# A change to a kernel

A Trainium2 kernel in raw Bass for eight cores. Each change is traced through the code before it is run; then its result is given, and at the end why.

## The inputs

From the reference program:

~~~python
kernel_name = 'mk_seq_preln_d1_jaxref_1024_7ed302'
def setup_inputs(seed: int = 0):
    np.random.seed(seed)
    _w = jnp.asarray
    def _L0_attn_setup():
        import jax, jax.numpy as jnp
        import numpy as np
        H = 16
        LN_EPS = 1e-05
        def _layernorm(x, g, b):
            mu = jnp.mean(x, axis=-1, keepdims=True)
            var = jnp.mean(jnp.square(x - mu), axis=-1, keepdims=True)
            return (x - mu) * jax.lax.rsqrt(var + LN_EPS) * g + b
        key = jax.random.key(seed)
        ks = jax.random.split(key, 4)
        B, T, D = (32, 1024, 1024)
        s = 1.0 / np.sqrt(D)
        return {'x': jax.random.normal(ks[0], (B, T, D), dtype=jnp.float32), 'ln_g': jnp.ones((D,), jnp.float32), 'ln_b': jnp.zeros((D,), jnp.float32), 'Wq': jax.random.normal(ks[1], (D, D), dtype=jnp.float32) * s, 'bq': jnp.zeros((D,), jnp.float32), 'Wk': jax.random.normal(ks[2], (D, D), dtype=jnp.float32) * s, 'bk': jnp.zeros((D,), jnp.float32), 'Wv': jax.random.normal(ks[3], (D, D), dtype=jnp.float32) * s, 'bv': jnp.zeros((D,), jnp.float32)}
    _L0_attn_in = _L0_attn_setup()
    def _L0_ffn_setup():
        import jax, jax.numpy as jnp
        import numpy as np
        DIM = 1024
        HIDDEN = 3072
        SCALE = 1.0 / 127.0
        def _dequant(w_int, dtype):
            return w_int.astype(dtype) * jnp.asarray(SCALE, dtype)
        key = jax.random.key(seed)
        k_x, k_g, k_u, k_d = jax.random.split(key, 4)
        x = jax.random.normal(k_x, (4, 2048, DIM), dtype=jnp.float32)
        w_gate = jax.random.randint(k_g, (HIDDEN, DIM), -127, 128, dtype=jnp.int32)
        w_up = jax.random.randint(k_u, (HIDDEN, DIM), -127, 128, dtype=jnp.int32)
        w_down = jax.random.randint(k_d, (DIM, HIDDEN), -127, 128, dtype=jnp.int32)
        return {'x': x, 'w_gate': w_gate, 'w_up': w_up, 'w_down': w_down}
    _L0_ffn_in = _L0_ffn_setup()
    _d = {
        "L0_attn_x": _L0_attn_in["x"],
        "L0_attn_ln_g": _L0_attn_in["ln_g"],
        "L0_attn_ln_b": _L0_attn_in["ln_b"],
        "L0_attn_Wq": _L0_attn_in["Wq"],
        "L0_attn_bq": _L0_attn_in["bq"],
        "L0_attn_Wk": _L0_attn_in["Wk"],
        "L0_attn_bk": _L0_attn_in["bk"],
        "L0_attn_Wv": _L0_attn_in["Wv"],
        "L0_attn_bv": _L0_attn_in["bv"],
        "L0_ffn_w_gate": _L0_ffn_in["w_gate"],
        "L0_ffn_w_up": _L0_ffn_in["w_up"],
        "L0_ffn_w_down": _L0_ffn_in["w_down"],
    }
    _x0 = _d["L0_attn_x"]
    _d["L0_attn_x"] = jax.random.normal(jax.random.fold_in(jax.random.key(seed), 1), (16, 2048, 1024), dtype=_x0.dtype)
    del _x0
    return _d
~~~

## The kernel

This version passes the check below. Parts that the changes do not touch are left out, as marked.

~~~python
import numpy as np
import concourse.bass as bass
import concourse.mybir as mybir
from concourse.bass_utils import run_bass_kernel_spmd
F32 = mybir.dt.float32
BF16 = mybir.dt.bfloat16
I32 = mybir.dt.int32
AF = mybir.ActivationFunctionType
AX = mybir.AxisListType
OP = mybir.AluOpType
NCORES = 8
T = 2048
D = 1024
HID = 3072
NSEQ = 2
TOK = NSEQ * T
NCH = TOK // 128
CPS = T // 128
# ... lines 19 to 27 stand in the diff
    def __init__(self, nc):
        self.nc = nc
        self.queue = {e: [] for e in self.ENGINES}
        self.count = {}
        self.handle = {}
        for name in self.SIGNAL.values():
            self._sem(name)
# ... lines 35 to 43 left out
    def op(self, eng, fn, *after, signal=True):
        if not signal:
            self.queue[eng].append((_flat(after), fn, None, 0))
            return None
        h, tok = self._bump(self.SIGNAL[eng], 1)
        self.queue[eng].append((_flat(after), fn, h, 1))
        return tok
    def dma(self, eng, sem, out, in_, *after):
        h, tok = self._bump("d_" + sem, 16)
        self.queue[eng].append((_flat(after), lambda e: e.dma_start(out=out, in_=in_), h, 16))
        return tok
# ... lines 55 to 72 left out
def _flat(tokens):
    out = []
    for t in tokens:
        if t is None:
# ... lines 77 to 79 left out
        else:
            out.append(t)
    return out
class Slots:
    def __init__(self, n):
        self.n = n
        self.free = [[] for _ in range(n)]
def build():
    nc = bass.Bass("TRN2", target_bir_lowering=False)
    def din(name, shape, dt=F32):
        return nc.dram_tensor(name, shape, dt, kind="ExternalInput").ap()
    def scratch(name, shape, dt):
        return nc.dram_tensor(name, shape, dt, kind="Internal").ap()
    x_in = din("x", [TOK, D])
    g_in = din("ln_g", [128, NDT])
    b_in = din("ln_b", [128, NDT])
    w_in = {w: din("W" + w, [NDT, 128, D]) for w in "qkv"}
# ... lines 97 to 110 stand in the diff
    s_m = scratch("s_m", [NSEQ, D], F32)
    arena = nc.alloc_sbuf_tensor("arena", [128, 207 * KB], mybir.dt.uint8)
    base = nc.lookup_mloc(arena).addr
    def A(name, shape, dt, kb):
        return nc.alloc_sbuf_tensor_at(name, shape, dt, offset=base + int(kb * KB)).ap()
    ident = A("ident_f", [128, 128], F32, 0)
    ones = A("ones", [128, 128], F32, 0.5)
    identb = A("ident_b", [128, 128], BF16, 1)
    st = A("st", [128, NCH, 12], F32, 1.25)
    st3 = A("st3", [128, NCH, 6], F32, 2.75)
# ... lines 121 to 126 left out
    bst = A("bst", [128, 2, 12], F32, 4)
    rq = A("rq", [128, 2, 16], F32, 4.25)
    mrow = A("mrow", [NDT, NSEQ, 128], F32, 4.5)
    att = A("att", [128, NSEQ, NDT, 130], F32, 8)
# ... lines 131 to 145 stand in the diff
    xt = A("xt", [128, 8, 2, NDT, 128], BF16, 128.5)
    x1 = A("x1", [128, 2, D], F32, 160.5)
    wkst = A("wkst", [128, NDT, D], F32, 84.5)
    t1 = A("t1", [128, D], F32, 168.5)
    hl1 = A("hl1", [128, 2, D], BF16, 172.5)
    bk_bc = A("bk_bc", [128, D], F32, 176.5)
    bv_bc = A("bv_bc", [128, D], F32, 180.5)
# ... lines 153 to 174 stand in the diff
    pfree = [[] for _ in range(8)]
    turn = [0]
    def next_bank():
        i = turn[0] % 4
        turn[0] += 1
        return i
    def mm(out, lhsT, rhs, start, stop, *after, signal=False):
        return P.op("tensor", lambda e: e.matmul(out, lhsT, rhs, start=start, stop=stop,
                                                 skip_group_check=True), *after, signal=signal)
    def group(pairs, *after, bank=None):
        i = next_bank() if bank is None else bank
        tok = None
        for n, (lhsT, rhs) in enumerate(pairs):
            last = n == len(pairs) - 1
            tok = mm(pb[i], lhsT, rhs, n == 0, last, *((list(after) + pfree[i]) if n == 0 else ()),
                     signal=last)
        return i, tok
    def dve(fn, *after):
        return P.op("vector", fn, *after)
    def act(fn, *after):
        return P.op("scalar", fn, *after)
    def pool(fn, *after):
        return P.op("gpsimd", fn, *after)
    xs = Slots(4)
    xtok = {}
    def load_x(c, i):
        xtok[c] = P.dma("sync", f"x{i}", xbuf(i), x_in[c * 128:(c + 1) * 128, :], xs.free[i])
    load_x(0, 0)
    c_id = P.dma("gpsimd", "c0", ident, ident_in[:, :])
# ... lines 204 to 208 left out
    def moments(src, dst, i, *after):
        a = dve(lambda e: e.bn_stats(out=bst[:, i, 0:6], in_=src[:, 0:512]), *after, bfree[i])
        b = dve(lambda e: e.bn_stats(out=bst[:, i, 6:12], in_=src[:, 512:1024]))
        g = dve(lambda e: e.bn_aggr(out=dst[:, 0:2],
                                    in_=bst[:, i, :].rearrange("p (g x) -> p g x", x=6)), a, b)
        bfree[i] = [g]
        return g
# ... lines 216 to 229 left out
    tfree = [[], []]
    hlfree = [[], []]
    def normal(src, scale, shift, j, *after):
        t, hl = tbuf[j], hlbuf[j]
        a = act(lambda e: e.activation(out=t, in_=src, func=AF.Identity, bias=shift, scale=scale),
                *after, tfree[j])
        b = dve(lambda e: e.tensor_copy(out=hl[:, 0], in_=t), a, hlfree[j])
        d = dve(lambda e: e.tensor_sub(out=hl[:, 1], in0=t, in1=hl[:, 0]), b)
        tfree[j] = [d]
        return a, d
    def turned(j, ready, dst, *after):
        hl = hlbuf[j]
        out = []
        for v in range(2):
            for k in range(NDT):
                tok = P.op("tensor", lambda e, v=v, k=k: e.transpose(
                    pbb[v][:, k * 128:(k + 1) * 128], hl[:, v, k * 128:(k + 1) * 128], identb),
                    *((ready, c_idb, pfree[6 + v]) if k == 0 else ()), signal=k == NDT - 1)
            flat = dst[:, v].rearrange("p a b -> p (a b)")
            if v == 0:
                m = act(lambda e, flat=flat, v=v: e.copy(flat, pbb[v]), tok, *after)
            else:
                m = dve(lambda e, flat=flat, v=v: e.tensor_copy(out=flat, in_=pbb[v]), tok, *after)
            pfree[6 + v] = [m]
            out.append(m)
        hlfree[j] = [tok]
        return out
# ... lines 257 to 260 left out
    def weight_pair(w, slot, k, buf, ld):
        hi = act(lambda e: e.activation(out=wsl[slot][:, 0, k, :], in_=buf, func=AF.Copy,
                                        scale=g_col[:, k:k + 1]), ld, c_g, wfree[slot])
        lo = dve(lambda e: e.scalar_tensor_tensor(out=wsl[slot][:, 1, k, :], in0=buf,
# ... lines 265 to 276 left out
    def weight_tile(w, slot, k):
        i = nst[0] % 2
        nst[0] += 1
        buf = stage[:, i, :]
# ... lines 281 to 283 left out
        stg.free[i] = [wtok[w][-1]]
    wsum = {}
    wtok = {w: [] for w in "qkv"}
    def bias_row(w, dst, src, banks=(None, None)):
        nonlocal accfree
        ld = P.dma("sync", "brow" + w, dst, src.partition_broadcast(128))
        out = []
        for h in range(2):
            hs = slice(h * 512, (h + 1) * 512)
            i, tok = group([(ones, acc[:, hs])], c_ones, wsum[w], bank=banks[h])
            m = dve(lambda e, i=i, hs=hs: e.tensor_add(out=dst[:, hs], in0=dst[:, hs], in1=pb[i]),
                    tok, ld)
            pfree[i] = [m]
            out.append(m)
        accfree = [tok]
        return out
    def bias_col(w):
        nonlocal accfree
        ld = P.dma("sync", "bqc", bq_in_col, bq_in[:, :])
        i = next_bank()
        for k in range(NDT):
            tok = mm(pb[i][:, k:k + 1], acc[:, k * 128:(k + 1) * 128], ones[:, 0:1], True, True,
                     *((wsum[w], pfree[i]) if k == 0 else ()), signal=k == NDT - 1)
        m = dve(lambda e: e.tensor_add(out=bq_col, in0=bq_in_col, in1=pb[i][:, 0:NDT]), tok, ld)
        pfree[i] = [m]
        accfree = [tok]
        return m
    def project(w, slot, tile, h, *after, bank=None):
        hs = slice(h * 512, (h + 1) * 512)
        pairs = []
        for k in range(NDT):
# ... lines 315 to 327 stand in the diff
    xstore = {}
    xready = {}
    kfree = [[], []]
    kstore = {}
# ... lines 332 to 335 left out
    def prep_a(c):
        sready[c] = stats(c, c % 4)
    def prep_b(c):
        s = st[:, c, :]
        a, nready[c] = normal(xbuf(c % 4), s[:, 7:8], s[:, 9:10], c % 2, sready[c][0])
        xs.free[c % 4] = [a]
    def prep_c(c):
        i = c % 8
        xready[c] = turned(c % 2, nready[c], xt[:, i], xts.free[i])
        xstore[c] = P.dma("gpsimd", f"xst{i}", s_xT[c],
                          xt[:, i].rearrange("p v a b -> p (v a b)"), xready[c])
    def max_done(s):
        out = []
        for h in range(2):
            i = next_bank()
            for j in range(4):
                k = 4 * h + j
                tok = P.op("tensor", lambda e, i=i, j=j, k=k: e.transpose(
                    pb[i][:, j * 128:(j + 1) * 128], kmax[:, s, k * 128:(k + 1) * 128], ident),
                    *((kmtok[s], c_id, pfree[i]) if j == 0 else ()), signal=j == 3)
            m = dve(lambda e, i=i, h=h: e.tensor_reduce(
                out=mcol[:, s, 4 * h:4 * h + 4], in_=pb[i].rearrange("p (a b) -> p a b", b=128),
                axis=AX.X, op=OP.max), tok)
# ... lines 359 to 364 left out
        pfree[i] = [m]
# ... lines 366 to 378 left out
    first = [next_bank(), next_bank()]
    for k in range(NDT):
# ... lines 381 to 385 left out
        for h in range(2):
            for n, (a, b) in enumerate(((0, 0), (0, 1), (1, 0))):
                tok = mm(pb[first[h]], xt[:, 0, a, k, :], wsl[0][:, b, k, h * 512:(h + 1) * 512],
                         k == 0 and n == 0, k == NDT - 1 and n == 2,
                         *((wtok["k"][k], xready[0]) if n == 0 else ()),
                         signal=k == NDT - 1 and n == 2)
# ... lines 392 to 408 left out
    klast = None
    for c in range(NCH):
# ... lines 411 to 416 left out
        ev = []
        for h in range(2):
            hs = slice(h * 512, (h + 1) * 512)
            pi, tok = early[c][h] if c in early else project("k", 0, xt[:, i], h, xready[c])
# ... lines 421 to 426 left out
        xts.free[i] = [tok, xstore[c]]
        klast = tok
# ... lines 429 to 444 left out
    kls = Slots(3)
    for i in range(3):
        kls.free[i] = []
    klk = {}
# ... lines 449 to 452 left out
    ekready = {}
    vready = {}
    attready = {}
    def load_k(c):
        i = c % 3
        klk[c] = P.dma("sync", f"kl{i}", kl[:, i, :], s_k[c * 128:(c + 1) * 128, :], kstore[c], kls.free[i])
# ... lines 459 to 468 left out
        kls.free[i] = [b]
# ... lines 470 to 473 left out
        ekready[c] = (b, estok)
    def attend(c):
        s, j = c // CPS, c % 2
        b0 = 4 + 2 * s
        for p in range(NDT):
            tok = mm(pb[b0 + p // 4][:, (p % 4) * 128:(p % 4 + 1) * 128],
# ... lines 480 to 482 left out
                     signal=p == NDT - 1)
# ... lines 484 to 488 left out
    def sums_done(s):
        nonlocal esfree
        i = next_bank()
        for p in range(NDT):
            tok = mm(pb[i][:, p:p + 1], esum[:, p * 128:(p + 1) * 128], ones[:, 0:1], True, True,
                     *((estok, c_ones, pfree[i]) if p == 0 else ()), signal=p == NDT - 1)
        esfree = [tok]
        r = dve(lambda e: e.reciprocal(out=rk[:, s, :], in_=pb[i][:, 0:NDT]), tok)
        pfree[i] = [r]
        rkready[s] = r
    def attend_done(s, last):
# ... lines 500 to 502 left out
        for n in range(2):
            for q in range(2):
                ps = slice(64 * q, 64 * q + 64)
                m = dve(lambda e, n=n, q=q, ps=ps: e.tensor_tensor(
                    out=att[ps, s, 4 * n:4 * n + 4, 64 * q:64 * q + 64],
                    in0=pb[b0 + n][ps, :].rearrange("p (a b) -> p a b", b=128)[:, :, 64 * q:64 * q + 64],
                    in1=rk[ps, s, 4 * n:4 * n + 4].unsqueeze(2).to_broadcast([64, 4, 64]),
                    op=OP.mult), r, last, c_att)
                out.append(m)
            pfree[b0 + n] = [out[-2], out[-1]]
        attready[s] = out
    for c in range(4):
        load_xt(32 + c, c)
# ... lines 516 to 521 stand in the diff
        if c + 4 < NCH:
            load_xt(32 + c + 4, c + 4)
        if c + 2 < NCH:
            load_k(c + 2)
        ev = []
        for h in range(2):
            hs = slice(h * 512, (h + 1) * 512)
            pi, tok = project("v", 1, xt[:, i], h, xready[c])
            m = dve(lambda e, pi=pi, hs=hs, c=c: e.tensor_add(
                out=vs[:, c % 2, hs], in0=pb[pi], in1=bv_bc[:, hs]), tok, c_bv, vfree[c % 2])
            pfree[pi] = [m]
            ev.append(m)
            if h == 0 and c > 0:
                attend(c - 1)
            if h == 0 and (c + 1) % CPS == 0:
                sums_done(c // CPS)
            if h == 0 and c + 1 < NCH:
                exps(c + 1)
        vready[c] = ev
        xts.free[i] = [tok]
        if 1 <= c <= NDT:
# ... lines 543 to 590 stand in the diff
        src = pb[b][:, 0:130 * m_].rearrange("p (a b) -> p a b", b=130)
        a = dve(lambda e: e.reciprocal(out=r.rearrange("p (a b) -> p a b", b=2), in_=src[:, :, 128:130]), tok)
        m = dve(lambda e: e.tensor_tensor(
            out=yt[:, 384 * n:384 * n + 128 * m_].rearrange("p (a l) -> p a l", l=64),
            in0=src[:, :, 0:128].rearrange("p a (h l) -> p a h l", l=64),
            in1=r.rearrange("p (a b) -> p a b", b=2).unsqueeze(3).to_broadcast([128, m_, 2, 64]),
            op=OP.mult), a, ytfree)
        pfree[b] = [m]
# ... lines 599 to 651 stand in the diff
            pairs = []
            for d in range(NDT):
                for a, v in ((0, 0), (0, 1), (1, 0)):
                    pairs.append((wsl[0][:, a, d, es], xt[:, s0:s0 + 4, v, d, :]))
            pi, tok = group(pairs, wtok["q"][-1], [xready[4 * b + j] for j in range(4)])
            i = nq % 3
            nq += 1
            m = act(lambda e, pi=pi, i=i, k=k: e.activation(out=qs[:, i, :], in_=pb[pi], func=AF.Exp,
                                                            bias=bq_col[:, k:k + 1]), tok, c_bq, qfree[i])
# ... lines 661 to 758 stand in the diff
    return nc
_NC_CACHE = {}
def kernel(**inputs):
    def arr(name, dt=np.float32):
        return np.asarray(inputs[name], dtype=dt)
    x = np.ascontiguousarray(arr("L0_attn_x"))
# ... lines 765 to 767 left out
        _NC_CACHE["main"] = build()
    nc = _NC_CACHE["main"]
    def cols(v):
# ... lines 771 to 779 stand in the diff
        "Wq": wt("L0_attn_Wq"),
        "Wk": wt("L0_attn_Wk"),
        "Wv": wt("L0_attn_Wv"),
# ... lines 783 to 790 stand in the diff
    for c in range(NCORES):
        m = dict(common)
        m["x"] = np.ascontiguousarray(x[c * per:(c + 1) * per].reshape(per * x.shape[1], x.shape[2]))
        in_maps.append(m)
    res = run_bass_kernel_spmd(nc, in_maps, core_ids=list(range(NCORES)))
    out = np.concatenate([np.asarray(r["out"]) for r in res.results], axis=0)
    return out.reshape(B, x.shape[1], x.shape[2])
~~~

## The check

Each version is built for the chip and then run in the instruction-level simulator with its race detector on. The run must end, and the outputs must be finite and agree with the reference within bounds. A version can fail by a data race, a semaphore race, a deadlock, NaN or inf, wrong values, a read of memory that it has not written, or a refusal by the build. The simulator fills memory that was never written with NaN and refuses most reads of bytes that still belong to an earlier tile. The race detector takes semaphore waits and drains, with what follows from them, as order. Queue order serves between TensorE's matmuls and transposes, except in the row-tile case below; on another engine it does not order a compute instruction's write after an earlier compute instruction's read, whatever the distance. It also counts as data races, when nothing orders them, two engines on one PSUM bank and 32-partition quadrant, reads included; two matmuls from different row tiles of one tiling mode into one bank and quadrant; and two Pool instructions in which different Q7 cores both read or both write the same 16 partitions, the cores being counted from each operand's start partition. A wait on an engine's compute instruction covers its earlier compute instructions. Most reads of SBUF or PSUM bytes last written under another tensor's name are refused, padding included.

## Change 1, to the kernel above

~~~diff
--- before.py
+++ after.py
@@ -19,9 +19,22 @@
 NDT = D // 128
 NHC = HID // 128
 NBLK = TOK // 512
+NPAIR = NHC // 2
+NSB = TOK // 1024
 EPS = 1e-5
 QS = 1.0 / 127.0
 KB = 1024
+SEQ = (3, 2, 1, 5, 4, 7, 6)
+BANK = {3: "P", 2: "Q", 1: "R", 5: "P", 4: "Q", 7: "R", 6: "T"}
+ASUM = {1: (11, 22, OP.add), 2: (21, 22, OP.add), 5: (11, 12, OP.add),
+        6: (21, 11, OP.subtract), 7: (12, 22, OP.subtract)}
+BSUM = {1: (11, 22, OP.add), 3: (12, 22, OP.subtract), 4: (21, 11, OP.subtract),
+        6: (11, 12, OP.add), 7: (21, 22, OP.add)}
+APLAIN = {3: 11, 4: 22}
+BPLAIN = {2: 11, 5: 22}
+APLACE = {1: 0, 2: 1, 5: 2, 6: 3, 7: 4, 3: 5, 4: 6}
+BPLACE = {1: 0, 3: 1, 4: 2, 6: 3, 7: 4, 2: 5, 5: 6}
+WBLOCK = {11: 5, 22: 6, 12: 7, 21: 8}
 class Prog:
     ENGINES = ("sync", "gpsimd", "vector", "scalar", "tensor")
     SIGNAL = {"tensor": "te", "vector": "dv", "scalar": "ac", "gpsimd": "po"}
@@ -97,14 +110,15 @@
     bq_in = din("bq", [128, NDT])
     bk_in = din("bk", [D])
     bv_in = din("bv", [D])
-    wgu_in = din("wgu", [NHC, 128, 2 * D], I32)
-    wd_in = din("wd", [128, NHC * D], I32)
+    wgu_in = din("wgu", [NPAIR, 2, 128, 4 * 512], I32)
+    wd_in = din("wd", [NPAIR, 128, 4 * 512], I32)
     ident_in = din("ident", [128, 128])
     out_hbm = nc.dram_tensor("out", [TOK, D], F32, kind="ExternalOutput").ap()
-    s_wgu = scratch("s_wgu", [NHC, 128, 2 * D], BF16)
-    s_wd = scratch("s_wd", [128, NHC * D], BF16)
+    s_wgu = scratch("s_wgu", [NPAIR, 2, 128, 7 * 512], BF16)
+    s_wd = scratch("s_wd", [7, 128, NPAIR, 512], BF16)
     s_xT = scratch("s_xT", [NCH, 128, 2 * D], BF16)
-    s_hT = scratch("s_hT", [NCH, 128, 2 * D], BF16)
+    s_n = scratch("s_n", [NSB, 7, 4, 128, D], BF16)
+    s_g = scratch("s_g", [NCH // 2, 7, 128, NPAIR, 256], BF16)
     s_k = scratch("s_k", [TOK, D], F32)
     s_qT = scratch("s_qT", [NDT, 128, TOK], F32)
     s_h = scratch("s_h", [TOK, D], F32)
@@ -131,15 +145,19 @@
     x0 = A("x0", [128, 2, D], F32, 16.5)
     t0 = A("t0", [128, D], F32, 24.5)
     hl0 = A("hl0", [128, 2, D], BF16, 28.5)
-    ht = A("ht", [128, 2, NDT, 128], BF16, 32.5)
-    qc = A("qc", [128, 2, NDT, 128], F32, 36.5)
-    rb = A("rb", [128, D], F32, 44.5)
-    yt = A("yt", [128, D], F32, 48.5)
     kst = A("kst", [128, 2, D], F32, 32.5)
     kmax = A("kmax", [128, NSEQ, D], F32, 40.5)
     ek = A("ek", [128, 2, D], F32, 32.5)
     vs = A("vs", [128, 2, D], F32, 40.5)
     esum = A("esum", [128, D], F32, 48.5)
+    qc = A("qc", [128, 2, NDT, 128], F32, 24.5)
+    rb = A("rb", [128, D], F32, 32.5)
+    yt = A("yt", [128, D], F32, 36.5)
+    ty = A("ty", [128, D], F32, 40.5)
+    nb = A("nb", [128, 4, 512], F32, 44.5)
+    nsum = A("nsum", [128, 2, 512], F32, 116.5)
+    npr = A("npr", [128, 2, 2, 512], BF16, 120.5)
+    wb = [A(f"wb{i}", [128, 9, 512], BF16, kb) for i, kb in enumerate((160.5, 169.5, 16.5))]
     wsl = [A(f"w{i}", [128, 2, NDT, D], BF16, 52.5 + 32 * i) for i in range(2)]
     stage = A("stage", [128, 2, D], F32, 116.5)
     acc = A("acc", [128, D], F32, 124.5)
@@ -153,22 +171,21 @@
     m_bc = A("m_bc", [128, NSEQ, D], F32, 184.5)
     kl = A("kl", [128, 3, D], F32, 192.5)
     qs = A("qs", [128, 3, 512], F32, 192.5)
-    wd_a = A("wd_a", [128, 16, D], BF16, 52.5)
-    ring = A("ring", [128, 6, 2, NDT, 128], BF16, 84.5)
-    ost = A("ost", [128, 2, 512], F32, 108.5)
-    h1 = A("h1", [128, 2, D], F32, 112.5)
-    h_b = A("h_b", [128, 4, 2, 512], BF16, 120.5)
-    h_a = A("h_a", [128, 16, 2, 512], BF16, 128.5)
-    hx = A("hx", [128, 4, 2, NDT, 128], BF16, 160.5)
-    wd_b = A("wd_b", [128, 8, D], BF16, 176.5)
-    h_c = A("h_c", [128, 4, 2, 512], BF16, 192.5)
-    gt = A("gt", [128, 3, 512], F32, 200.5)
+    nx = [A(f"nx{i}", [128, 4, 2, 4, 128], BF16, 160.5 + 8 * i if i < 4 else 84.5 + 8 * (i - 4))
+          for i in range(7)]
+    ring = [A(f"ring{i}", [128, 7, 4, 128], BF16, kb) for i, kb in enumerate((108.5, 198.5, 52.5, 59.5))]
+    hf = A("hf", [128, 9, 512], F32, 66.5)
+    ho = A("ho", [128, 7, 4, 2, 128], BF16, 128.5)
+    ps = A("ps", [128, 2, 3, 512], F32, 142.5)
+    gt = [A(f"gt{i}", [128, 512], F32, kb) for i, kb in enumerate((124.5, 126.5, 154.5, 156.5))]
+    wdn = [A(f"wdn{i}", [128, NPAIR, 512], BF16, kb)
+           for i, kb in enumerate((16.5, 28.5, 40.5, 160.5, 172.5, 84.5, 96.5))]
+    hring = [A(f"hr{i}", [128, NPAIR, 2, 128], BF16, kb)
+             for i, kb in enumerate((108.5, 198.5, 116.5, 52.5, 58.5, 64.5, 70.5))]
+    h1 = [A(f"h1{i}", [128, 2, D], F32, kb) for i, kb in enumerate((184.5, 76.5))]
+    ost = A("ost", [128, 4, 512], F32, 128.5)
     def xbuf(i):
         return x0[:, i, :] if i < 2 else x1[:, i - 2, :]
-    def hid(hc):
-        return h_a[:, hc] if hc < 16 else (h_b[:, hc - 16] if hc < 20 else h_c[:, hc - 20])
-    def wdown(hc):
-        return wd_a[:, hc] if hc < 16 else wd_b[:, hc - 16]
     pb = [nc.alloc_psum_tensor(f"pb{i}", [128, 512], F32).ap() for i in range(8)]
     pbb = [pb[6 + v].bitcast(BF16) for v in range(2)]
     P = Prog(nc)
@@ -315,13 +332,33 @@
             for a, b in ((0, 0), (0, 1), (1, 0)):
                 pairs.append((tile[:, a, k, :], wsl[slot][:, b, k, hs]))
         return group(pairs, wtok[w][-1], *after, bank=bank)
-    cast = []
-    def cast_piece(n):
-        if n < NHC:
-            cast.append(P.dma("gpsimd", "cast", s_wgu[n], wgu_in[n]))
-        elif n < NHC + 12:
-            s = slice((n - NHC) * 2 * D, (n - NHC + 1) * 2 * D)
-            cast.append(P.dma("gpsimd", "cast", s_wd[:, s], wd_in[:, s]))
+    wbs = Slots(3)
+    wbl = {}
+    wbsum = {}
+    wgu_st = {}
+    wd_st = {}
+    NPIECE = 3 * NPAIR
+    def piece_load(n):
+        i = n % 3
+        src = wgu_in[n // 2, n % 2] if n < 2 * NPAIR else wd_in[n - 2 * NPAIR]
+        wbl[n] = P.dma("gpsimd", f"wb{i}", wb[i][:, 5:9, :].rearrange("p a b -> p (a b)"), src, wbs.free[i])
+    def piece_sum(n):
+        buf = wb[n % 3]
+        sums, place = (ASUM, APLACE) if n < 2 * NPAIR else (BSUM, BPLACE)
+        wbsum[n] = [dve(lambda e, m=m, a=a, b=b, op=op: e.tensor_tensor(
+            out=buf[:, place[m], :], in0=buf[:, WBLOCK[a], :], in1=buf[:, WBLOCK[b], :], op=op),
+            wbl[n], wbs.free[n % 3]) for m, (a, b, op) in sums.items()]
+    def piece_store(n):
+        i = n % 3
+        if n < 2 * NPAIR:
+            t = P.dma("sync", f"wbs{i}", s_wgu[n // 2, n % 2], wb[i][:, 0:7, :].rearrange("p a b -> p (a b)"),
+                      wbsum[n])
+            wgu_st[n] = t
+        else:
+            t = P.dma("sync", f"wbs{i}", s_wd[:, :, n - 2 * NPAIR, :].transpose([1, 0, 2]), wb[i][:, 0:7, :],
+                      wbsum[n])
+            wd_st[n - 2 * NPAIR] = t
+        wbs.free[i] = [t]
     sready = {}
     nready = {}
     xts = Slots(8)
@@ -516,6 +553,9 @@
     for c in range(2):
         load_k(c)
     exps(0)
+    kend = [klast, kfree[0], kfree[1], tfree, hlfree, ev, xs.free]
+    for i in range(3):
+        wbs.free[i] = kend
     c_bq = None
     for c in range(NCH):
         i = c % 8
@@ -543,48 +583,60 @@
             weight_tile("q", 0, c - 1)
         if c == NDT + 1:
             c_bq = bias_col("q")
-        if c % 2 == 0:
-            cast_piece(c)
-            cast_piece(c + 1)
+        for n in ((c, c + 1) if c == 0 else (c + 1,)):
+            piece_load(n)
+        piece_sum(c)
+        if c > 0:
+            piece_store(c - 1)
     attend(NCH - 1)
     vlast = tok
-    cast_piece(32)
-    cast_piece(33)
-    cast_piece(34)
-    cast_piece(35)
+    klast3 = list(kls.free[0]) + list(kls.free[1]) + list(kls.free[2])
+    vend = [vlast, vready[NCH - 1], klast3]
+    piece_store(NCH - 1)
+    for n in range(NCH + 1, NPIECE):
+        piece_load(n)
+    for n in range(NCH, NPIECE):
+        piece_sum(n)
+        piece_store(n)
     qstore = {}
     hstore = {}
-    htstore = {}
     qcs = Slots(2)
     qcl = {}
     rbfree = []
     ytfree = []
-    htfree = []
+    tyfree = []
+    nbfree = []
     rbtok = {}
     yparts = {}
-    hready = {}
-    n3 = {}
-    first_y = [True]
-    def y_load(c):
-        nonlocal rbfree
-        i = c % 2
-        extra = [attready[1], ekready[NCH - 1][1]] if first_y[0] else []
-        first_y[0] = False
-        load_x(c, i)
+    yorder = [8 * b + 4 * h + j for b in range(NSB) for j in range(4) for h in range(2)]
+    ystart = [attready[1], ekready[NCH - 1][1], vend, wbs.free]
+    ysl = {c: n % 2 for n, c in enumerate(yorder)}
+    nstore = {}
+    nbtok = {}
+    nsfree = [[ystart], [ystart]]
+    npfree = [[ystart], [ystart]]
+    nread = []
+    def y_fetch(c):
+        i = ysl[c]
+        extra = ystart if c in yorder[:2] else []
+        xtok[c] = P.dma("sync", f"x{i}", x0[:, i, :], x_in[c * 128:(c + 1) * 128, :], xs.free[i], extra)
         qcl[c] = P.dma("sync", f"qc{i}", qc[:, i], s_qT[:, :, c * 128:(c + 1) * 128].transpose([1, 0, 2]),
                        [qstore[(k, c // 4)] for k in range(NDT)], qcs.free[i], extra)
-        rbtok[c] = act(lambda e: e.activation(out=rb, in_=xbuf(i), func=AF.Identity,
+    def y_base(c):
+        nonlocal rbfree
+        i = ysl[c]
+        rbtok[c] = act(lambda e: e.activation(out=rb, in_=x0[:, i, :], func=AF.Identity,
                                               bias=st[:, c, 8:9], scale=st[:, c, 10:11]),
-                       xtok[c], sready[c], rbfree, extra)
+                       xtok[c], sready[c], rbfree, ystart if c == yorder[0] else [])
         xs.free[i] = [rbtok[c]]
         yparts[c] = []
     def y_part(c, n):
         nonlocal ytfree
-        s, i = c // CPS, c % 2
-        b = 4 + n % 2
-        ps = range(3 * n, min(3 * n + 3, NDT))
-        m_ = len(ps)
-        for j, p in enumerate(ps):
+        s, i = c // CPS, ysl[c]
+        b = 6 + n % 2
+        heads = range(3 * n, min(3 * n + 3, NDT))
+        m_ = len(heads)
+        for j, p in enumerate(heads):
             tok = mm(pb[b][:, j * 130:(j + 1) * 130], qc[:, i, p, :], att[:, s, p, :], j == 0, True,
                      *((qcl[c], attready[s], pfree[b]) if j == 0 else ()), signal=j == m_ - 1)
         r = rq[:, n % 2, 0:2 * m_]
@@ -599,53 +651,128 @@
         yparts[c].append(m)
         if n == 2:
             qcs.free[i] = [tok]
+    ytok = {}
     def y_sum(c):
-        nonlocal ytfree, rbfree
+        nonlocal ytfree
         m = pool(lambda e: e.tensor_add(out=rb, in0=rb, in1=yt), yparts[c], rbtok[c])
         ytfree = [m]
-        hready[c] = m
+        ytok[c] = m
         hstore[c] = P.dma("gpsimd", "hst", s_h[c * 128:(c + 1) * 128, :], rb, m)
+    def y_var(c):
+        s = st3[:, c, :]
+        g = moments(rb, s, ysl[c], ytok[c])
+        ytok[c] = dve(lambda e: e.tensor_scalar_add(out=s[:, 2:3], in0=s[:, 1:2], scalar1=EPS), g)
+    def y_root(c):
+        s = st3[:, c, :]
+        ytok[c] = act(lambda e: e.activation(out=s[:, 3:4], in_=s[:, 2:3], func=AF.Sqrt), ytok[c])
+    def y_scale(c):
+        s = st3[:, c, :]
+        q = dve(lambda e: e.reciprocal(out=s[:, 4:5], in_=s[:, 3:4]), ytok[c])
+        ytok[c] = dve(lambda e: e.tensor_scalar(out=s[:, 5:6], in0=s[:, 4:5], scalar1=s[:, 0:1],
+                                                scalar2=-1.0, op0=OP.mult, op1=OP.mult), q)
     def y_norm(c):
         nonlocal rbfree
         s = st3[:, c, :]
-        g = moments(rb, s, c % 2, hready[c])
-        v = dve(lambda e: e.tensor_scalar_add(out=s[:, 2:3], in0=s[:, 1:2], scalar1=EPS), g)
-        r = act(lambda e: e.activation(out=s[:, 3:4], in_=s[:, 2:3], func=AF.Sqrt), v)
-        q = dve(lambda e: e.reciprocal(out=s[:, 4:5], in_=s[:, 3:4]), r)
-        n = dve(lambda e: e.tensor_scalar(out=s[:, 5:6], in0=s[:, 4:5], scalar1=s[:, 0:1], scalar2=-1.0,
-                                          op0=OP.mult, op1=OP.mult), q)
-        a, n3[c] = normal(rb, s[:, 4:5], s[:, 5:6], 0, n)
+        a = act(lambda e: e.activation(out=ty, in_=rb, func=AF.Identity, bias=s[:, 5:6], scale=s[:, 4:5]),
+                ytok[c], tyfree)
+        ytok[c] = a
         rbfree = [a, hstore[c]]
     def y_turn(c):
-        nonlocal htfree
-        ev = turned(0, n3[c], ht, htfree)
-        htstore[c] = P.dma("gpsimd", "htst", s_hT[c], ht.rearrange("p v a b -> p (v a b)"), ev)
-        htfree = [htstore[c]]
-    def y_steps(c):
-        def four():
-            y_sum(c)
-            y_norm(c)
-        def five():
-            if c + 1 < NCH:
-                y_load(c + 1)
-        return [lambda: y_part(c, 0), lambda: y_part(c, 1), lambda: y_part(c, 2), four, five,
-                lambda: y_turn(c)]
-    qfree = [[klk[NCH - 3 + i]] for i in range(3)]
-    for i in range(3):
-        qfree[i] = list(kls.free[0]) + list(kls.free[1]) + list(kls.free[2])
+        nonlocal tyfree
+        toks = []
+        for h in range(2):
+            for k in range(4):
+                tok = P.op("tensor", lambda e, h=h, k=k: e.transpose(
+                    pb[6 + h][:, k * 128:(k + 1) * 128], ty[:, (4 * h + k) * 128:(4 * h + k + 1) * 128], ident),
+                    *((ytok[c], c_id, pfree[6 + h]) if k == 0 else ()), signal=k == 3)
+            toks.append(tok)
+        tyfree = [tok]
+        ytok[c] = toks
+    def y_blocks(c):
+        half = c % 8 // 4
+        for h in range(2):
+            m = act(lambda e, h=h: e.copy(nb[:, 2 * half + h, :], pb[6 + h]), ytok[c][h], nbfree)
+            pfree[6 + h] = [m]
+            nbtok[(half, h)] = m
+    nblock = {11: 0, 21: 1, 12: 2, 22: 3}
+    def y_product(b, j, n):
+        nonlocal nbfree, nread
+        i = n % 2
+        if n < 7:
+            m = SEQ[n]
+            ready = list(nbtok.values())
+            if m in BSUM:
+                x, y, op = BSUM[m]
+                src = nsum[:, i, :]
+                ready = dve(lambda e: e.tensor_tensor(out=src, in0=nb[:, nblock[x], :],
+                                                      in1=nb[:, nblock[y], :], op=op), ready, nsfree[i])
+            else:
+                src = nb[:, nblock[BPLAIN[m]], :]
+            hi = act(lambda e: e.copy(npr[:, i, 0, :], src), ready, npfree[i])
+            nread.append((src, hi, ready))
+        if n > 0:
+            src, hi, ready = nread.pop(0)
+            k = (n - 1) % 2
+            lo = dve(lambda e: e.tensor_sub(out=npr[:, k, 1, :], in0=src, in1=npr[:, k, 0, :]), hi, ready,
+                     npfree[k])
+            nsfree[k] = [lo, hi]
+            nstore[(b, n - 1, j)] = P.dma("gpsimd", f"npr{k}", s_n[b, n - 1, j],
+                                          npr[:, k].rearrange("p v t -> p (v t)"), lo)
+            npfree[k] = [nstore[(b, n - 1, j)]]
+            nbfree = [lo, hi]
+    def y_steps(b):
+        out = []
+        for n, c in enumerate(yorder[8 * b:8 * b + 8]):
+            g = 8 * b + n
+            nxt = yorder[g + 1] if g + 1 < NCH else None
+            def begin(c=c, nxt=nxt):
+                if nxt is not None:
+                    y_fetch(nxt)
+                y_part(c, 0)
+            def norm(c=c, nxt=nxt):
+                y_norm(c)
+                if nxt is not None:
+                    y_base(nxt)
+            out += [begin, lambda c=c: y_part(c, 1), lambda c=c: y_part(c, 2), lambda c=c: y_sum(c),
+                    lambda c=c: y_var(c), lambda c=c: y_root(c), lambda c=c: y_scale(c), norm,
+                    lambda c=c: y_turn(c), lambda c=c: y_blocks(c)]
+            if n % 2 == 1:
+                out += [lambda j=n // 2, m=m: y_product(b, j, m) for m in range(8)]
+        return out
+    class Steps:
+        def __init__(self, steps, calls):
+            self.steps, self.calls, self.done, self.turn = steps, calls, 0, 0
+        def __call__(self):
+            self.turn += 1
+            upto = min(len(self.steps), len(self.steps) * self.turn // self.calls)
+            while self.done < upto:
+                self.steps[self.done]()
+                self.done += 1
+    rfree = [[vend], [vend], [], []]
+    rld = {}
+    def load_ring(n):
+        i = n % 4
+        k = n % (2 * NPAIR)
+        rld[n] = P.dma("sync", f"ring{i}", ring[i].rearrange("p m a b -> p (m a b)"), s_wgu[k // 2, k % 2],
+                       wgu_st[k], rfree[i])
+    nxfree = [[vend, wbs.free] for _ in range(7)]
+    nxld = {}
+    def load_nx(b, n):
+        nxld[(b, n)] = P.dma("sync", f"nx{n}", nx[n].rearrange("p j v a t -> p j (v a t)"),
+                             s_n[b, n].transpose([1, 0, 2]), [nstore[(b, n, j)] for j in range(4)], nxfree[n])
+    qfree = [[klast3] for _ in range(3)]
     nq = 0
     def load_q_block(b):
         for j in range(4):
             load_xt(64 + 4 * b + j, 4 * b + j)
     load_q_block(0)
     load_q_block(1)
-    steps = []
+    fill = None
     for b in range(NBLK):
-        if b == 4:
-            y_load(0)
-            for c in range(4):
-                f = y_steps(c)
-                steps += [f[0], f[1], f[2], f[3], f[4], None, f[5], None]
+        if b == 2:
+            y_fetch(yorder[0])
+            y_base(yorder[0])
+            fill = Steps(y_steps(0), 44)
         s0 = 4 * (b % 2)
         for k in range(NDT):
             es = slice(k * 128, (k + 1) * 128)
@@ -661,98 +788,210 @@
             pfree[pi] = [m]
             qstore[(k, b)] = P.dma("gpsimd", f"qst{i}", s_qT[k, :, b * 512:(b + 1) * 512], qs[:, i, :], m)
             qfree[i] = [qstore[(k, b)]]
-            if steps:
-                f = steps.pop(0)
-                if f is not None:
-                    f()
+            if fill:
+                fill()
         for j in range(4):
             xts.free[s0 + j] = [tok]
         if b + 2 < NBLK:
             load_q_block(b + 2)
     qlast = tok
-    wlast = cast[-1]
-    rfree = [[vlast] for _ in range(6)]
-    rld = {}
-    def load_ring(n):
-        i = n % 6
-        rld[n] = P.dma("sync", f"ring{i}", ring[:, i].rearrange("p g a b -> p (g a b)"), s_wgu[n % NHC],
-                       wlast, rfree[i])
-    hxfree = []
-    hxld = {}
-    def load_hx(b):
-        hxld[b] = [P.dma("sync", f"hx{j}", hx[:, j].rearrange("p v a b -> p (v a b)"), s_hT[4 * b + j],
-                         htstore[4 * b + j], hxfree) for j in range(4)]
-    for n in range(6):
-        load_ring(n)
-    load_hx(0)
-    steps = [f for c in range(4, NCH) for f in y_steps(c)]
-    wdl = [P.dma("sync", "wda", wd_a.rearrange("p a b -> p (a b)"), s_wd[:, 0:16 * D], wlast, qlast),
-           P.dma("sync", "wdb", wd_b.rearrange("p a b -> p (a b)"), s_wd[:, 16 * D:], wlast)]
+    rfree[2] = [qlast]
+    rfree[3] = [qlast]
+    load_ring(0)
+    load_ring(1)
+    for n in range(7):
+        load_nx(0, n)
+    load_ring(2)
+    load_ring(3)
+    bank6 = [0]
+    psfree = [[qlast, qfree], [qlast, qfree]]
+    nset = [0]
+    def strassen(pairs_of, after_of, use12, use21, use11, use22, step):
+        k = nset[0] % 2
+        nset[0] += 1
+        s3, s2, s1 = ps[:, k, 0, :], ps[:, k, 1, :], ps[:, k, 2, :]
+        free = psfree[k]
+        bank, tok, kept = {}, {}, {}
+        for m in SEQ:
+            r = BANK[m]
+            first = r not in bank
+            if first:
+                bank[r] = bank6[0] % 6
+                bank6[0] += 1
+            i = bank[r]
+            pairs = pairs_of(m)
+            for n, (lhsT, rhs) in enumerate(pairs):
+                last = n == len(pairs) - 1
+                t = mm(pb[i], lhsT, rhs, first and n == 0, last,
+                       *((after_of(m), pfree[i] if first else kept[r]) if n == 0 else ()), signal=last)
+            tok[m] = t
+            if m == 3:
+                kept[r] = act(lambda e, i=i: e.copy(s3, pb[i]), t, free)
+            elif m == 2:
+                kept[r] = act(lambda e, i=i: e.copy(s2, pb[i]), t, free)
+                diff = pool(lambda e: e.tensor_sub(out=s3, in0=s3, in1=s2), kept["P"], kept["Q"])
+            elif m == 1:
+                kept[r] = act(lambda e, i=i: e.copy(s1, pb[i]), t, free)
+                both = pool(lambda e: e.tensor_add(out=s1, in0=s1, in1=s3), kept["R"], diff)
+            elif m == 5:
+                p_read = use12(i, t)
+            elif m == 4:
+                q_read = use21(i, t)
+                a = dve(lambda e, i=i: e.tensor_add(out=s2, in0=pb[i], in1=s3), t, diff)
+                b = dve(lambda e, j=bank["P"]: e.tensor_sub(out=s2, in0=s2, in1=pb[j]), a, tok[5])
+                pfree[bank["P"]] = [p_read, b]
+                pfree[i] = [q_read, a]
+            elif m == 7:
+                c = dve(lambda e, i=i: e.tensor_add(out=s2, in0=pb[i], in1=s2), t, b)
+                pfree[i] = [c]
+                u11 = use11(s2, c)
+            else:
+                c = dve(lambda e, i=i: e.tensor_add(out=s1, in0=pb[i], in1=s1), t, both)
+                pfree[i] = [c]
+                u22 = use22(s1, c)
+            step(m, t)
+        psfree[k] = [u11, u22, a, both]
+    hblock = {11: 0, 12: 1, 21: 2, 22: 3}
+    hffree = [[] for _ in range(9)]
+    hofree = [[] for _ in range(7)]
+    gtfree = [[qfree], [qfree], [qfree], [qfree]]
+    gstore = {}
+    lastmm = [None]
+    wdl = {}
+    hld = {}
+    hrfree = [[] for _ in range(7)]
+    def load_down(n, *after):
+        wdl[n] = P.dma("sync", f"wdn{n}", wdn[n].rearrange("p a b -> p (a b)"),
+                       s_wd[BPLACE[SEQ[n]]].rearrange("p a b -> p (a b)"), list(wd_st.values()), *after)
+    def load_hr(n):
+        j, k = divmod(n, 7)
+        hld[n] = P.dma("sync", f"hr{n % 7}", hring[n % 7].rearrange("p a v t -> p (a v t)"),
+                       s_g[j, k].rearrange("p a b -> p (a b)"),
+                       [gstore[(j // 4, p, k)] for p in range(NPAIR)], hrfree[n % 7])
+    for b in range(NSB):
+        fill = Steps(y_steps(b + 1), 150) if b + 1 < NSB else None
+        if b == NSB - 1:
+            yend = [nsfree, npfree, nbfree, tyfree, ytfree, rbfree, qcs.free, xs.free]
+            for n in range(3):
+                load_down(n, yend)
+            hrfree[2] = yend
+        for p in range(NPAIR):
+            n = (b * NPAIR + p) * 2
+            gtok = {}
+            htok = {}
+            def operands(n):
+                return lambda m: [(ring[n % 4][:, APLACE[m], k, :], nx[SEQ.index(m)][:, :, v, k, :])
+                                  for k in range(4) for v in range(2)]
+            def silu(q, t, src, *after):
+                gtok[q] = act(lambda e: e.activation(out=gt[q], in_=src, func=AF.Silu, scale=QS), t, gtfree[q],
+                              *after)
+                return gtok[q]
+            def gated(q, t, src):
+                htok[q] = dve(lambda e: e.scalar_tensor_tensor(
+                    out=hf[:, q, :], in0=src, scalar=QS, in1=gt[q], op0=OP.mult, op1=OP.mult),
+                    t, gtok[q], hffree[q])
+                gtfree[q] = [htok[q]]
+                return htok[q]
+            def step(m, t):
+                lastmm[0] = t
+                if fill:
+                    fill()
+                if p == NPAIR - 1 and step.u == 1:
+                    nxfree[SEQ.index(m)] = [t]
+                    if b + 1 < NSB:
+                        load_nx(b + 1, SEQ.index(m))
+            for u, use in enumerate((silu, gated)):
+                step.u = u
+                strassen(operands(n + u), lambda m, n=n + u: (rld[n], nxld[(b, SEQ.index(m))]),
+                         lambda i, t: use(2, t, pb[i]), lambda i, t: use(1, t, pb[i]),
+                         lambda src, t: use(0, t, src), lambda src, t: use(3, t, src), step)
+                rfree[(n + u) % 4] = [lastmm[0]]
+                if n + u + 4 < 2 * NPAIR * NSB:
+                    load_ring(n + u + 4)
+            reads = {q: [] for q in range(4)}
+            for k, m in enumerate(SEQ):
+                if m in ASUM:
+                    x, y, op = ASUM[m]
+                    x, y = hblock[x], hblock[y]
+                    q = 4 + list(ASUM).index(m)
+                    src = hf[:, q, :]
+                    ready = pool(lambda e, src=src, x=x, y=y, op=op: e.tensor_tensor(
+                        out=src, in0=hf[:, x, :], in1=hf[:, y, :], op=op), htok[x], htok[y], hffree[q])
+                    reads[x].append(ready)
+                    reads[y].append(ready)
+                else:
+                    q = hblock[APLAIN[m]]
+                    src = hf[:, q, :]
+                    ready = htok[q]
+                src = src.rearrange("p (j t) -> p j t", t=128)
+                hi = act(lambda e, src=src, k=k: e.copy(ho[:, k, :, 0, :], src), ready, hofree[k])
+                lo = dve(lambda e, src=src, k=k: e.tensor_sub(out=ho[:, k, :, 1, :], in0=src,
+                                                              in1=ho[:, k, :, 0, :]), hi, ready, hofree[k])
+                if q >= 4:
+                    hffree[q] = [lo]
+                else:
+                    reads[q].append(lo)
+                gstore[(b, p, k)] = P.dma(
+                    "gpsimd", f"ho{k}", s_g[4 * b:4 * b + 4, k, :, p, :].transpose([1, 0, 2]),
+                    ho[:, k].rearrange("p j v t -> p j (v t)"), lo)
+                hofree[k] = [gstore[(b, p, k)]]
+            for q in range(4):
+                hffree[q] = reads[q]
+    hend = [lastmm[0], hffree, hofree, gtfree, psfree]
+    hrfree[0] = [rfree[0]]
+    hrfree[1] = [rfree[1]]
+    for i in range(3, 7):
+        hrfree[i] = hend
     h1s = Slots(2)
+    h1s.free = [hend, hend]
     h1ld = {}
-    def load_h1(c):
-        i = c % 2
-        h1ld[c] = P.dma("sync", f"h1{i}", h1[:, i, :], s_h[c * 128:(c + 1) * 128, :], hstore[c], h1s.free[i])
-    gfree = [[], [], []]
-    hfree = [qlast, qfree[0], qfree[1], qfree[2]]
-    ofree = [[], []]
+    ofree = [hend, hend, hend, hend]
     outs = []
-    for b in range(NBLK):
-        hready_b = {}
-        for hc in range(NHC):
-            n = b * NHC + hc
-            gi = n % 3
-            banks = []
-            for u in range(2):
-                pairs = []
-                for k in range(NDT):
-                    for v in range(2):
-                        pairs.append((ring[:, n % 6, u, k, :], hx[:, :, v, k, :]))
-                banks.append(group(pairs, rld[n], hxld[b]))
-                if u == 0:
-                    sg = act(lambda e, gi=gi, i=banks[0][0]: e.activation(
-                        out=gt[:, gi, :], in_=pb[i], func=AF.Silu, scale=QS), banks[0][1], gfree[gi])
-                    pfree[banks[0][0]] = [sg]
-            rfree[n % 6] = [banks[1][1]]
-            mu = dve(lambda e, gi=gi, i=banks[1][0]: e.scalar_tensor_tensor(
-                out=gt[:, gi, :], in0=pb[i], scalar=QS, in1=gt[:, gi, :], op0=OP.mult, op1=OP.mult),
-                banks[1][1], sg)
-            pfree[banks[1][0]] = [mu]
-            dst = hid(hc)
-            hi = act(lambda e, gi=gi, dst=dst: e.copy(dst[:, 0], gt[:, gi, :]), mu, hfree)
-            lo = dve(lambda e, gi=gi, dst=dst: e.tensor_sub(out=dst[:, 1], in0=gt[:, gi, :], in1=dst[:, 0]), hi)
-            gfree[gi] = [lo]
-            hready_b[hc] = lo
-            if n + 6 < NBLK * NHC:
-                load_ring(n + 6)
-            if steps:
-                steps.pop(0)()
-        hxfree = [banks[1][1]]
-        if b == 0:
-            load_h1(0)
-            load_h1(1)
-        if b + 1 < NBLK:
-            load_hx(b + 1)
-        for tc in range(4):
-            c = 4 * b + tc
-            for half in range(2):
-                hs = slice(half * 512, (half + 1) * 512)
-                pairs = []
-                for hc in range(NHC):
-                    for v in range(2):
-                        pairs.append((hid(hc)[:, v, tc * 128:(tc + 1) * 128], wdown(hc)[:, hs]))
-                pi, tok = group(pairs, [hready_b[hc] for hc in range(NHC)], wdl)
-                m = dve(lambda e, pi=pi, half=half, c=c, hs=hs: e.scalar_tensor_tensor(
-                    out=ost[:, half, :], in0=pb[pi], scalar=QS, in1=h1[:, c % 2, hs],
-                    op0=OP.mult, op1=OP.add), tok, h1ld[c], ofree[half])
-                pfree[pi] = [m]
-                o = P.dma("gpsimd", f"out{half}", out_hbm[c * 128:(c + 1) * 128, hs], ost[:, half, :], m)
-                ofree[half] = [o]
-                outs.append(o)
-            h1s.free[c % 2] = [m]
-            if c + 2 < NCH:
-                load_h1(c + 2)
-        hfree = [tok]
+    def load_h1(j):
+        i = j % 2
+        for h in range(2):
+            c = 8 * (j // 4) + 4 * h + j % 4
+            h1ld[(j, h)] = P.dma("sync", f"h1{i}{h}", h1[i][:, h, :], s_h[c * 128:(c + 1) * 128, :],
+                                 hstore[c], h1s.free[i])
+    for n in range(3):
+        load_hr(n)
+    load_down(3, hend)
+    load_hr(3)
+    load_down(4, hend)
+    load_hr(4)
+    load_down(5, hend)
+    load_hr(5)
+    load_down(6, hend)
+    load_hr(6)
+    load_h1(0)
+    load_h1(1)
+    for j in range(NCH // 2):
+        last = []
+        def write(q, t, src, j=j):
+            h, w = q // 2, q % 2
+            c = 8 * (j // 4) + 4 * h + j % 4
+            ws = slice(w * 512, (w + 1) * 512)
+            m = dve(lambda e: e.scalar_tensor_tensor(out=ost[:, q, :], in0=src, scalar=QS,
+                                                     in1=h1[j % 2][:, h, ws], op0=OP.mult, op1=OP.add),
+                    t, h1ld[(j, h)], ofree[q])
+            o = P.dma("gpsimd", f"out{q}", out_hbm[c * 128:(c + 1) * 128, ws], ost[:, q, :], m)
+            ofree[q] = [o]
+            outs.append(o)
+            last.append(m)
+            return m
+        def step(m, t, j=j):
+            n = 7 * j + SEQ.index(m)
+            hrfree[n % 7] = [t]
+            if n + 7 < 7 * (NCH // 2):
+                load_hr(n + 7)
+        strassen(lambda m, j=j: [(hring[SEQ.index(m)][:, p, v, :], wdn[SEQ.index(m)][:, p, :])
+                                 for p in range(NPAIR) for v in range(2)],
+                 lambda m, j=j: (hld[7 * j + SEQ.index(m)], wdl[SEQ.index(m)]),
+                 lambda i, t: write(1, t, pb[i]), lambda i, t: write(2, t, pb[i]),
+                 lambda src, t: write(0, t, src), lambda src, t: write(3, t, src), step)
+        h1s.free[j % 2] = last
+        if j + 2 < NCH // 2:
+            load_h1(j + 2)
     P.op("sync", lambda e: e.nop(), outs, signal=False)
     with nc.Block() as block:
         P.emit(block)
@@ -771,9 +1010,12 @@
         return np.ascontiguousarray(v.reshape(NDT, 128).T)
     def wt(name):
         return np.ascontiguousarray(arr(name).T).reshape(NDT, 128, D)
-    gu = np.stack([arr("L0_ffn_w_gate", np.int32), arr("L0_ffn_w_up", np.int32)])
-    gu = gu.reshape(2, NHC, 128, NDT, 128).transpose(1, 4, 0, 3, 2)
-    wd = arr("L0_ffn_w_down", np.int32).reshape(D, NHC, 128).transpose(2, 1, 0)
+    def blocks(w):
+        w = w.reshape(2, NPAIR, 128, 2, 4, 128).transpose(0, 3, 1, 5, 4, 2)
+        return np.stack([w[0, 0], w[1, 1], w[0, 1], w[1, 0]], axis=2)
+    gu = np.stack([blocks(arr("L0_ffn_w_gate", np.int32)), blocks(arr("L0_ffn_w_up", np.int32))], axis=1)
+    wd = arr("L0_ffn_w_down", np.int32).T.reshape(2, NPAIR, 128, 2, 512)
+    wd = np.stack([wd[0, :, :, 0], wd[1, :, :, 1], wd[0, :, :, 1], wd[1, :, :, 0]], axis=2)
     common = {
         "ln_g": cols(arr("L0_attn_ln_g")),
         "ln_b": cols(arr("L0_attn_ln_b")),
@@ -783,8 +1025,8 @@
         "bq": cols(arr("L0_attn_bq")),
         "bk": arr("L0_attn_bk"),
         "bv": arr("L0_attn_bv"),
-        "wgu": np.ascontiguousarray(gu).reshape(NHC, 128, 2 * D),
-        "wd": np.ascontiguousarray(wd).reshape(128, NHC * D),
+        "wgu": np.ascontiguousarray(gu).reshape(NPAIR, 2, 128, 4 * 512),
+        "wd": np.ascontiguousarray(wd).reshape(NPAIR, 128, 4 * 512),
         "ident": np.eye(128, dtype=np.float32),
     }
     in_maps = []
~~~

### Trace

1. The diff, hunk by hunk.
   - Constants: Strassen tables `SEQ`, `BANK`, `ASUM`, `BSUM` and placements.
   - DRAM: `wgu_in`/`wd_in` reshaped; `s_wgu` and `s_wd` hold seven blocks; `s_n` and `s_g` are new.
   - SBUF: `qc`, `rb`, `yt` move; `ty`, `nb`, `nsum`, `npr`, `wb`, `nx`, `ring`, `hf`, `ho`, `ps`, `gt`, `wdn`, `hring`, `h1`, `ost` are new or moved.
   - Weights: `piece_load`/`piece_sum`/`piece_store` replace `cast_piece`, on semaphores `wb{i}` and `wbs{i}`.
   - The attention tail becomes `y_fetch` to `y_product` on banks 6 and 7.
   - FFN: `strassen` on banks 0-5, with `load_ring`, `load_nx`, `load_down`, `load_hr`.
   - Host: block-wise packing of the weights.

2. Is the algebra right? P gets M3 then M5, so M3+M5. Q gets M2+M4, R gets M1+M7, T gets M6. `s3` becomes M3-M2 and `s1` becomes M1+M3-M2. At m=4, `s2` = (M2+M4)+(M3-M2) = M3+M4, then minus (M3+M5) gives M4-M5. At m=7 R plus `s2` is C11; at m=6 T plus `s1` is C22. All four blocks are correct. In gate/up, A is the weight, so C12 is hidden half 0 and token half 1. The call `use(2, ...)` names the transposed block 21, which suits the down product.

3. Does accumulation survive the pause? The second user of a bank issues `start=False`. Its bits stay set, because each call's four banks are distinct modulo 6 and the transposes use 6 and 7. The second group waits on `kept[r]`. This closes.

4. SBUF placement. `ring[1]` is 198.5 to 205.5 KiB and `qs` ends at 192.5+6 = 198.5. `ring[1]` lies over `kl`, and its `rfree` holds `vend`, which contains `klast3`. The top is 205.5 KiB against an arena of 207, and every new tile is placed inside that arena. `wb[0]` and `wb[1]` lie over `x1`, `t1`, `hl1` and `bk_bc`; `kend` lists their users. `nx` 0-3 fill 160.5 to 192.5 and wait on `vend` and `wbs.free`. `hf` and `ho` lie over `wsl[0]` and `xt`; their writers depend on FFN matmuls issued after `qlast`. No placement fault appears.

5. Are `s_n` tokens present when `load_nx` needs them? `Steps(y_steps(0), 44)` gets 48 calls, from b=2 to 7, so superblock 0 completes. Later ones use 150 of 168 calls, and the first `load_nx(b + 1, ...)` is at call 162. This closes.

6. What do the queued lambdas in `y_product` capture? `op` stores `fn` in `self.queue`, and the lambda takes the engine `e`, so it runs when the block is emitted, after `y_product` has returned. The function assigns `src` for product n, builds `hi = act(lambda e: e.copy(npr[:, i, 0, :], src), ...)`, and then runs `src, hi, ready = nread.pop(0)`. The lambdas have no `src=src` default. So at emission every lambda of trip n sees the popped `src`, that of n-1.
   - n=0: no pop; `nsum[0]` is written and copied as meant.
   - n=1 (m=2): `hi` should copy `nb` block 11 and instead copies `nsum[0]`. The `lo` for n=0 reads `nsum[0]`.
   - n=2 (m=1): the sum's `out=src` is now `nb` block 0, so B11+B22 overwrites B11. The `lo` for n=1 reads that same block.
   - n=4 (m=4): the sum overwrites the B22 block.
   - n=6 (m=6): the sum goes to `nsum[1]`; the `lo` for n=5 reads `nsum[1]`.
   The values in `s_n` are therefore wrong on every schedule.

7. Does step 6 also leave accesses unordered? At n=2 the VectorE sum writes `nb[:, 0, :]`, and the next VectorE instruction, the `lo` for n=1, reads it. That `lo` waits on `hi` of n=1, on the old `ready` (the `nbtok` tokens) and on `npfree[1]`. None of these is the n=2 sum. The Trainium skill, in "VectorE: DVE Perf Modes", says that the drain does not make a same-engine read-after-write safe. The pair has no wait, so it is unordered. The same pair recurs at n=6 on `nsum[1]`. This is met during the Q phase, from the n=2 call of `y_product` on.

8. PSUM sharing in `strassen`, gate pass (u=0, `use` is `silu`). At m=4, `q_read = use21(i, t)` is a ScalarE activation reading `pb[i]` after `t` and `gtfree`. The next line, `a = dve(... in0=pb[i], in1=s3), t, diff)`, is a VectorE read of the same bank on all 128 partitions. Does `diff` order them? It follows `kept["P"]` and `kept["Q"]`, ScalarE copies issued before both silus. So nothing places `a` after `q_read`, or `q_read` after `a`. The "PSUM" page of the Trainium skill states that two engines on one bank and quadrant collide, reads against reads included.

9. Bank P has the same shape: `p_read` is a ScalarE silu after m=5, and `b` reads `pb[bank["P"]]` on VectorE after `a` and `tok[5]`. Neither waits on `p_read`. In the up pass and in the down product both readers are VectorE, so only the gate passes collide: NPAIR × NSB = 48 of them.

10. Remaining places. `piece_sum` waits on its load and on the slot's previous store. Ring slots are freed by the last matmul of their product set. `hring` loads wait on all twelve `gstore` tokens. `wdn` loads wait on every `wd_st`. `strassen`'s own lambdas bind `i=i`, and its `s1`, `s2`, `s3` are not rebound. No wait cycle shows: `y_fetch` asks only for Q blocks already issued.

11. Weighing. Step 6 gives wrong numbers, but outputs are compared only at the end. Steps 7, 8 and 9 are unordered accesses that a race detector meets during the run: first the VectorE pair on `nb`, then the ScalarE/VectorE reads of one bank in the gate pass. The bank pair stands independently of how closures are evaluated. The forecast is a data race, with wrong values as the second-ranked fault.

Verdict before the run: it fails with a data race (chance of passing: 3 in 100).

### Result

The version failed with a data race.

~~~text
RaceCondition: Single-core race (core 0)
WRITE(wb2_75) without proper synchronization with prior op READ(wb2_75) which is DVE instruction #781, but this WRITE is only synchronized with DVE instructions through #773. The current op is SDMA packets on SWDGE queue 0 (qPoolDynamic) engines 0,1,2,3,4,5,6,7,8,9,10,11,12,13,14,15 (#100 on engine 0).
Prior Instruction I-5622 : DVE TensorTensor out=[dt.bfloat16@wb2_75_set+1536:[[4608, 128], [1, 512]]] in=[dt.bfloat16@wb2_75_set+2560:[[4608, 128], [1, 512]], dt.bfloat16@wb2_75_set+3584:[[4608, 128], [1, 512]]] op=AluOpType.add  update:S[dv]++1
Current Instruction I-1888 :  PL DMACopy out=[dt.bfloat16@wb2_75_set+2560:[[4608, 128], [1, 2048]]] in=[dt.int32@wd_set+2883584:[[2048, 128], [1, 2048]]] queue=qPoolDynamic mode=Copy oob_is_err=True cce_op=AluOpType.bypass single_packet=False ant_dge_precooked=False  update:S[d_wb2]+=16
~~~

## Trying a fix

The write's source offset 2883584 is 11 × 262144, so it is `wd_in[11]`: `piece_load(35)`, slot 2. The prior `add` reads blocks 5 and 7 of `wb2` into block 3, which is `BSUM[6]`, here of piece 32. The added loop loads 33, 34 and 35 before piece 32 is summed or stored. `wbs.free[2]` therefore still holds the store of piece 29, and nothing orders load 35 after the sum; step 10 missed this. Load 35 must follow store 32 and take its token, so it moves behind that store; slots 0 and 1 are already free for 33 and 34. Steps 6 to 9 name separate faults not reached here: the popped `src` gets its own name, and `a` and `b` wait for `q_read` and `p_read`.

~~~diff
--- before.py
+++ after.py
@@ -594,9 +594,11 @@
     vend = [vlast, vready[NCH - 1], klast3]
     piece_store(NCH - 1)
-    for n in range(NCH + 1, NPIECE):
+    for n in range(NCH + 1, NCH + 3):
         piece_load(n)
     for n in range(NCH, NPIECE):
         piece_sum(n)
         piece_store(n)
+        if n + 3 < NPIECE:
+            piece_load(n + 3)
     qstore = {}
     hstore = {}
@@ -712,7 +714,7 @@
             nread.append((src, hi, ready))
         if n > 0:
-            src, hi, ready = nread.pop(0)
+            old, hi, ready = nread.pop(0)
             k = (n - 1) % 2
-            lo = dve(lambda e: e.tensor_sub(out=npr[:, k, 1, :], in0=src, in1=npr[:, k, 0, :]), hi, ready,
+            lo = dve(lambda e: e.tensor_sub(out=npr[:, k, 1, :], in0=old, in1=npr[:, k, 0, :]), hi, ready,
                      npfree[k])
             nsfree[k] = [lo, hi]
@@ -838,6 +840,6 @@
             elif m == 4:
                 q_read = use21(i, t)
-                a = dve(lambda e, i=i: e.tensor_add(out=s2, in0=pb[i], in1=s3), t, diff)
-                b = dve(lambda e, j=bank["P"]: e.tensor_sub(out=s2, in0=s2, in1=pb[j]), a, tok[5])
+                a = dve(lambda e, i=i: e.tensor_add(out=s2, in0=pb[i], in1=s3), t, diff, q_read)
+                b = dve(lambda e, j=bank["P"]: e.tensor_sub(out=s2, in0=s2, in1=pb[j]), a, tok[5], p_read)
                 pfree[bank["P"]] = [p_read, b]
                 pfree[i] = [q_read, a]
~~~

Load 35 now waits for store 32, which waits for all five sums of piece 32. Every added token belongs to an operation issued earlier, so no wait cycle arises, and no space is added. With `old`, each queued `y_product` lambda keeps its own source. The two bank waits order the ScalarE reads before the VectorE reads. The remaining risk is a fault in the feed-forward part, which the run did not reach, or numerical error from the Strassen sums. Chance of passing: 77 in 100.

The patched version passed the check.

The run confirms that the patched version passes; it was not run on a chip. No hunk was tested alone, so none is proven singly. The patch cures the slot race. It gives up issuing load 35 before piece 32's sums, and the overlap of silu with `a`. `p_read` on `b` is spare: `a` waits for `q_read`, a later ScalarE instruction in the gate pass. Binding `src=src` in the lambdas would also mend `y_product`.

## Why change 1 failed

`Slots` enforces nothing: a load waits on `wbs.free[i]` as it stands at the call, so the slot's latest store must already be recorded. Before the change `cast_piece` copied DRAM to DRAM, with no slot to reuse. The rule comes from the code and the message. A chip would be harmed (not run): the DMA can replace piece 32's raw blocks before the sums or the store read them.

The trace in hindsight. The outcome was reached by a wrong cause. No step walked the tail of piece loads. Step 10 wrote "`piece_sum` waits on its load and on the slot's previous store", which is true, but it did not test whether `piece_load(35)` waits for piece 32. Step 11 is false in "first the VectorE pair on `nb`": the race reported is the DMA write to `wb2` against a VectorE read. Steps 6 to 9 rest on printed lines. The patched version has none of the faults they name: it pops into `old`, and `a` waits for `q_read` and `b` for `p_read`. The results neither confirm nor refute those faults, since the first run stopped at `wb2` and the patch mended all of them at once; alone they are not run. Steps 7 to 9 also rest on the left-out emit code adding no wait.

To carry over. When a load reuses a slot of a rotating buffer, in a tail loop as in the main one, check that the last use of the slot's earlier contents was issued before the load and that its token is in the slot's list by then, since the wait list is copied at the time of the call; otherwise, where that use is on another engine or queue than the load, as here, another wait must order the load after that use.
